# A change to a kernel

A Trainium2 kernel in raw Bass. Each change is traced through the code before it is run; then its result is given, and at the end why.

## The inputs

From the reference program:

~~~python
kernel_name = 'mk_adj_preln_d2_adj_r2_643c5d'
_drawn_inputs = setup_inputs
def setup_inputs(seed: int=0):
    np.random.seed(seed)
    _w = jnp.asarray
    def _rec_inputs():
        import jax
        import jax.numpy as jnp
        _gk = jax.random.key(seed)
        x = -0.000929 + 1 * jax.random.normal(jax.random.fold_in(_gk, 1), (4096, 128), jnp.float32)
        _w = (1.0 + jnp.arange(4096, dtype=jnp.float32)) ** (-0.5)
        _w = _w / _w.mean()
        _pij = jnp.clip(0.00195312 * _w[:, None] * _w[None, :], 0.0, 1.0)
        _a = jax.random.uniform(jax.random.fold_in(_gk, 2), (4096, 4096)) < _pij
        _a = jnp.logical_or(_a, jnp.eye(4096, dtype=bool))
        _af = _a.astype(jnp.float32)
        _af = _af * jax.random.uniform(jax.random.fold_in(_gk, 3), (4096, 4096), jnp.float32, 0.05, 1)
        adj = _af
        return (x, adj)
    x, adj = _rec_inputs()
    def _L0_gnn_setup():
        import jax, jax.numpy as jnp
        import numpy as np
        N, E, D = (4096, 4096, 128)
        key = jax.random.key(seed)
        k1, k2 = jax.random.split(key)
        X = jax.random.normal(k1, (N, D), dtype=jnp.float32)
        H = jax.random.uniform(k2, (N, E), dtype=jnp.float32)
        return {'X': X, 'H': H}
    _L0_gnn_all = _L0_gnn_setup()
    _L0_gnn_in = {k: v for k, v in _L0_gnn_all.items() if k in ()}
    del _L0_gnn_all
    def _L1_gnn_setup():
        import jax, jax.numpy as jnp
        import numpy as np
        N = 8192
        U = 128
        AVG_DEGREE = 32
        key = jax.random.key(seed)
        kx, ka, kw = jax.random.split(key, 3)
        x = jax.random.normal(kx, (N, U), dtype=jnp.float32)
        adj = (jax.random.uniform(ka, (N, N)) < AVG_DEGREE / N).astype(jnp.float32)
        W = jax.random.normal(kw, (U, U), dtype=jnp.float32) * 0.05
        b = jnp.zeros((U,), dtype=jnp.float32)
        return {'x': x, 'adj': adj, 'W': W, 'b': b}
    _L1_gnn_all = _L1_gnn_setup()
    _L1_gnn_in = {k: v for k, v in _L1_gnn_all.items() if k in ('W', 'b')}
    del _L1_gnn_all
    return {'x': x, 'adj': adj, 'L1_gnn_W': _L1_gnn_in['W'], 'L1_gnn_b': _L1_gnn_in['b']}
def setup_inputs(seed=0):
    import zlib
    import numpy as np
    out = dict(_drawn_inputs(seed))
    spreads = {'L1_gnn_b': (0.0, 0.1)}
    factors = {}
    for name, (base, spread) in spreads.items():
        noise = np.random.default_rng([zlib.crc32(name.encode()), seed]).standard_normal(out[name].shape)
        drawn = base * np.exp(spread * noise) if base else spread * noise
        out[name] = jnp.asarray(drawn.astype(out[name].dtype))
    for name, factor in factors.items():
        out[name] = (out[name] * factor).astype(out[name].dtype)
    return out
~~~

## The kernel

This version passes the check below. Lines that stand in the diff are not repeated here, as marked.

~~~python
import concourse.bass as bass
from concourse import mybir
from contextlib import ExitStack
P = 128
N = 4096
NT = N // P
EPS = 1e-5
FLT_MAX = 3.4028234663852886e38
SLAB = 256
SC = SLAB // P
RG = 8
NG = NT // RG
NS = N // SLAB
ITEMS = NS * NG
UNITS = 2
UT = RG // UNITS
RAW = 3
TRING = 6
LAG = 5
BODY = 12
TURNS = (ITEMS - NG) // BODY
POOL_UNITS = {(0, 1), (2, 1)}
HC = 2
GT = 4
N3G = NT // GT
SB = 32
QUARTERS = 4
QC = N // QUARTERS
BC = QC // (P // SB)
UC = 2
W3 = NT // UC
WQ = W3 // QUARTERS
# ... lines 33 to 39 stand in the diff
    x_tiles = x_in.rearrange("(t p) d -> p t d", p=P)
    out_tiles = out.rearrange("(t p) d -> p t d", p=P)
    adj_tiles = adj.rearrange("(t p) c -> p t c", p=P)
    adj_blocks = adj.rearrange("(t p) c -> p t c", p=SB)
    ctx = ExitStack()
    with ctx:
        def sb(name, shape, dt=f32, into=ctx):
            return into.enter_context(nc.sbuf_tensor(name, shape, dt))
        def ps(name, shape):
            return ctx.enter_context(nc.psum_tensor(name, shape, f32))
        def sem(name):
            return ctx.enter_context(nc.semaphore(name))
        x = sb("x", [P, NT, P])
        f_hi = sb("f_hi", [P, NT, P], f32r)
        f_lo = sb("f_lo", [P, NT, P], f32r)
        n1T = sb("n1T", [P, N])
        ident = sb("ident", [P, P])
        w = sb("w", [P, P])
        bias = sb("bias", [P, P])
        h2_hi = sb("h2_hi", [P, SC, P], f32r)
        h2_lo = sb("h2_lo", [P, SC, P], f32r)
        msgT = sb("msgT", [P, SLAB])
        u = sb("u", [P, 2, HC, P])
        degp = sb("degp", [P, BODY // NG, SC, NG])
        deg = sb("deg", [P, 5, SC])
        stats = sb("stats", [P, RG, 6])
        mv = sb("mv", [P, HC, 2])
        norm = sb("norm", [P, 4, HC])
        consts = sb("consts", [P, 3])
        mv0 = msgT[:, 0:2 * NT].rearrange("p (t two) -> p t two", two=2)
        norm0 = msgT[:, 2 * NT:6 * NT].rearrange("p (n t) -> p n t", n=4)
        UNIT = RG * P
        sweep1, sweep2 = ExitStack(), ExitStack()
        at_hi = sb("at_hi", [P, TRING * SC, UNIT], f32r, into=sweep1)
        at_lo = sb("at_lo", [P, TRING * SC, UNIT], f32r, into=sweep1)
        raw = sb("raw", [P, RAW, RG, SLAB], into=sweep1)
        a_hi = sb("a_hi", [P, UNITS, UT, SLAB], f32r, into=sweep1)
        a_lo = sb("a_lo", [P, UNITS, UT, SLAB], f32r, into=sweep1)
        sweep1.close()
# ... lines 79 to 85 stand in the diff
            raw3[n] = sb(f"raw3_{n}", [P, GROUP // SB, BC], into=sweep2)
        for n in (0, 1):
            turned[n] = sb(f"turned{n}", [P, UC, GROUP], into=sweep2)
        sweep2.close()
        t_ps = ps("t_ps", [P, 2, RG * P])
        p1_ps = ps("p1_ps", [P, 512])
        m_ps = ps("m_ps", [P, 512])
        p2_ps = ps("p2_ps", [P, 2, 512])
        x_loaded = [sem(f"x_loaded{n}") for n in range(4)]
        bias_loaded = sem("bias_loaded")
        consts_ready = sem("consts_ready")
        pool_const = sem("pool_const")
        raw_loaded = [sem(f"raw_loaded{n}") for n in range(RAW)]
        a_hi_ready = sem("a_hi_ready")
        a_lo_dve = sem("a_lo_dve")
        a_lo_pool = sem("a_lo_pool")
        p1_done = sem("p1_done")
        t_done = sem("t_done")
        at_hi_ready = sem("at_hi_ready")
        at_lo_ready = sem("at_lo_ready")
        p2_done = sem("p2_done")
        n1_summed = sem("n1_summed")
        msgT_copied = sem("msgT_copied")
        msg_turned = sem("msg_turned")
        norm_ready = sem("norm_ready")
# ... lines 111 to 117 stand in the diff
        xw_done = sem("xw_done")
        z_ready = sem("z_ready")
        silu_done = sem("silu_done")
        x1_ready = sem("x1_ready")
        raw3_loaded = [sem(f"raw3_loaded{n}") for n in range(QUARTERS)]
        t3_done = sem("t3_done")
        at3_hi_ready = sem("at3_hi_ready")
        at3_lo_dve = sem("at3_lo_dve")
        at3_lo_pool = sem("at3_lo_pool")
        m3_done = sem("m3_done")
        n2_copied = sem("n2_copied")
        y_ready = sem("y_ready")
        w_in_y_out = sem("w_in_y_out")
        block = ctx.enter_context(nc.Block())
        def per_item(i, j, rate, extra=0):
            return i * (BODY * rate) + (rate * j + extra)
        def slab_of(i, j):
            return i * (BODY // NG) + j // NG
        def lo_count(i, j, last_u, pool):
            def mine(g, n):
                return ((g, n) in POOL_UNITS) == pool
            per_slab = sum(mine(g, n) for g in range(NG) for n in range(UNITS))
            here = sum(mine(g, n) for g in range(NG) for n in range(UNITS)
                       if (g, n) <= (j % NG, last_u))
            return i * (per_slab * (BODY // NG)) + (per_slab * (j // NG) + here)
        def wait(eng, s, value):
            if not (isinstance(value, int) and value <= 0):
                eng.wait_ge(s, value)
        def wait_lo(eng, i, j, n):
            if (j % NG, n) in POOL_UNITS:
                eng.wait_ge(a_lo_pool, lo_count(i, j, n, True))
            else:
                eng.wait_ge(a_lo_dve, lo_count(i, j, n, False))
        def first_sweep(eng, item):
            for j in range(NG):
                item(0, j)
# ... lines 154 to 169 stand in the diff
                group(g, False, False)
            group(N3G - 1, False, True)
        def a_lo_unit(eng, i, j, n, done):
            eng.wait_ge(a_hi_ready, per_item(i, j, UNITS, n + 1))
            src = raw[:, j % RAW, n * UT:(n + 1) * UT, :]
            eng.tensor_tensor(a_lo[:, n], src, a_hi[:, n].bitcast(f32), ALU.subtract).then_inc(done, 1)
        @block.sync
        def _(sp):
            def load(i, j):
                if j >= RAW:
                    sp.wait_ge(p1_done, per_item(i, j - RAW, UNITS, UNITS))
                g = j % NG
# ... lines 182 to 188 stand in the diff
                        sp.wait_ge(*[(p1_done, ITEMS * UNITS), (p1_done, ITEMS * UNITS),
                                     (p2_done, 61 + 3), (p2_done, 63 + 3)][q])
                    else:
                        sp.wait_ge(t3_done, g * W3 + WQ * (q + 1 - QUARTERS))
                    for b in range(P // SB):
                        sp.dma_start(raw3[q][b * SB:(b + 1) * SB],
# ... lines 195 to 210 stand in the diff
                pe.matmul(out_ap, hi_w, hi_m, start=start, stop=False)
                pe.matmul(out_ap, hi_w, lo_m, start=False, stop=False)
                return pe.matmul(out_ap, lo_w, hi_m, start=False, stop=stop)
            def transposes(i, j):
                pe.wait_ge(raw_loaded[j % RAW], i * (16 * BODY // RAW) + 16 * (j // RAW + 1))
                for c in range(SC):
                    if j > 0:
                        pe.wait_ge(at_lo_ready, per_item(i, j, SC, SC + c - 1))
                    for t in range(RG):
                        mm = pe.transpose(t_ps[:, c, t * P:(t + 1) * P],
                                          raw[:, j % RAW, t, c * P:(c + 1) * P], ident[:, :])
                    mm.then_inc(t_done, 1)
            def turn_message(i, j):
                pe.wait_ge(msgT_copied, slab_of(i, j))
                for c in range(SC):
                    mm = pe.transpose(m_ps[:, c * P:(c + 1) * P], msgT[:, c * P:(c + 1) * P], ident[:, :])
                mm.then_inc(msg_turned, 1)
            def p1(i, j):
                if j % NG == 0:
                    wait(pe, msgT_copied, slab_of(i, j))
                for n in range(UNITS):
                    if j < NG and isinstance(i, int):
                        pe.wait_ge(h_ready, (j * RG + (n + 1) * UT) // HC)
                    pe.wait_ge(a_hi_ready, per_item(i, j, UNITS, n + 1))
                    wait_lo(pe, i, j, n)
                    for t in range(UT):
                        r = (j % NG) * RG + n * UT + t
# ... lines 238 to 252 stand in the diff
            for j in range(NG):
                transposes(0, j)
                p1(0, j)
            with pe.Fori(0, TURNS) as i:
                for j in range(NG, NG + BODY):
                    transposes(i, j)
                    if j % NG == 0:
                        turn_message(i, j)
                    p1(i, j)
                    p2(i, j - LAG, per_item(i, j, 1, -NG))
            def features_w(dst, nodes, done):
                for t in range(GT):
                    mm = pe.matmul(dst[:, t * P:(t + 1) * P], nodes(t), w[:, :], start=True, stop=True)
                mm.then_inc(done, 1)
            def xw(e):
                pe.wait_ge(n1_summed, ITEMS - 1 + e // 2)
# ... lines 269 to 296 stand in the diff
            xw(6)
            xw(7)
            def group(g, first, last):
                for j in range(W3):
                    m3(g, j, first)
                    if j == 2 and not first:
                        xw3(g - 1)
            second_sweep(pe, group)
# ... lines 305 to 317 stand in the diff
            def head(n):
# ... lines 319 to 325 stand in the diff
                    wait(act, p1_done, per_item(i, j, UNITS, n + 1 - UNITS))
                    act.activation(a_hi[:, n], raw[:, j % RAW, n * UT:(n + 1) * UT, :], ACT.Copy)\
                       .then_inc(a_hi_ready, 1)
                if j % NG == 1 and j > NG:
                    slab_relu(slab_of(i, j), per_item(i, j - 1, 1, -NG + 2))
                if j < NG:
                    for n in range(j * RG // HC, (j + 1) * RG // HC):
                        head(n)
                if j >= NG:
                    act.wait_ge(p2_done, per_item(i, j, 1, -NG + 1))
                for c in range(SC):
                    act.wait_ge(t_done, per_item(i, j, SC, c + 1))
                    act.activation(at_hi[:, (j % TRING) * SC + c, :], t_ps[:, c, :], ACT.Copy,
                                   accum_out=degp[:, (j // NG) % (BODY // NG), c, j % NG:j % NG + 1])\
                       .then_inc(at_hi_ready, 1)
                if j % NG == NG - 1:
                    act.wait_ge(p1_done, per_item(i, j, UNITS, UNITS))
                    wait(act, msg_turned, slab_of(i, j))
                    act.activation(msgT[:, :], p1_ps[:, 0:SLAB], ACT.Copy).then_inc(msgT_copied, 1)
            def slab_relu(s, p2_before):
                act.wait_ge(norm_ready, s + NG)
                act.wait_ge(h2_ready, s)
                act.wait_ge(p2_done, p2_before)
                relu(u[:, 1], u[:, 0], h2_hi, norm)
            first_sweep(act, item)
            slab_relu(NS, ITEMS - NG + 2)
# ... lines 352 to 365 stand in the diff
                x1_hi(e)
            for j in range(EARLY3):
                hi3(0, j)
            for e in range(4, 8):
                x1_hi(e)
            def group(g, first, last):
                for j in range(EARLY3 if first else 0, W3):
                    hi3(g, j)
                    if j == 1 and not first:
# ... lines 375 to 394 stand in the diff
                count = [0]
                def step(ins, between=lambda: None):
                    count[0] += 1
                    ins.then_inc(dve_step, 1)
# ... lines 399 to 407 stand in the diff
                step(ins)
# ... lines 409 to 415 stand in the diff
                tiles = slice(b * RG, (b + 1) * RG)
# ... lines 417 to 425 stand in the diff
                chain, count = chained((s - 1) * SLAB_STEPS + HEAD_STEPS)
                def step(ins, n=None):
                    chain(ins, (lambda: work(n)) if n is not None else lambda: None)
                dve.wait_ge(at_hi_ready, per_item(i, j, SC))
                dve.wait_ge(u_ready, s - 1 + NT // HC)
                total, inv, clamped, finite, inv_deg = (deg[:, n, :] for n in range(5))
                step(dve.tensor_reduce(total, degp[:, turn], AX.X, ALU.add), 0)
                step(dve.reciprocal(inv, total), 1)
                step(dve.tensor_scalar(clamped, inv, -FLT_MAX, FLT_MAX, ALU.max, ALU.min), 2)
                step(dve.tensor_tensor(finite, inv, clamped, ALU.is_equal), 3)
                step(dve.tensor_tensor(inv_deg, clamped, finite, ALU.mult), 4)
                dve.wait_ge(msg_turned, s)
                for c in range(SC):
                    row = x[:, bass.ds((s - 1) * SC + c, 1), :]
                    ins = dve.scalar_tensor_tensor(
                        out=u[:, 1, c:c + 1, :], in0=m_ps[:, c * P:(c + 1) * P].rearrange("p (a d) -> p a d", a=1),
                        scalar=inv_deg[:, c:c + 1], in1=row, op0=ALU.mult, op1=ALU.add)
                step(ins)
                for c in range(SC):
                    ins = dve.bn_stats(stats[:, c, :], u[:, 1, c])
                step(ins)
                dve.tensor_scalar(x[:, bass.ds((s - 1) * SC, SC), :], u[:, 1], 1.0, None, ALU.mult)
                for c in range(SC):
# ... lines 449 to 462 stand in the diff
                    head_statistics(j + 1)
                def work(n):
                    if n < UNITS and (j % NG, n) not in POOL_UNITS:
                        a_lo_unit(dve, i, j, n, a_lo_dve)
                    if n == UNITS and j < NG:
                        for chunk in range(j * RG // HC, (j + 1) * RG // HC):
                            head_split(chunk)
                    if n == UNITS and j >= NG:
                        sum_n1(j, per_item(i, j, 1, -NG))
                    if n > UNITS:
                        c = n - UNITS - 1
                        slot = (j % TRING) * SC + c
                        dve.wait_ge(at_hi_ready, per_item(i, j, SC, c + 1))
                        dve.tensor_tensor(at_lo[:, slot, :], t_ps[:, c, :], at_hi[:, slot, :].bitcast(f32),
                                          ALU.subtract).then_inc(at_lo_ready, 1)
                if j % NG == 0 and j > 0:
                    slab_norm(i, j, work)
                else:
                    for n in range(UNITS + 1 + SC):
                        work(n)
            first_sweep(dve, item)
            slab_norm(0, ITEMS, lambda n: None)
            dve.wait_ge(bias_loaded, 16)
            sum_n1(ITEMS, ITEMS - NG)
            sum_n1(ITEMS + 1, ITEMS - NG + 1)
            def add_bias(src, dst, done):
                four = "p (t d) -> p t d"
                dve.tensor_tensor(dst.rearrange(four, d=P), src.rearrange(four, d=P),
                                  bias[:, :].rearrange("p (a d) -> p a d", a=1).to_broadcast([P, GT, P]),
                                  ALU.add).then_inc(done, 1)
            def turn3(g, j):
                if j % WQ == 0:
# ... lines 495 to 521 stand in the diff
                        residual(g - 1)
# ... lines 523 to 534 stand in the diff
        def _(pool):
# ... lines 536 to 549 stand in the diff
                pool.tensor_tensor(dst[:, 1], stat[:, :, 0], minus, ALU.mult).then_inc(pool_step, 1)
                pool.wait_ge(pool_step, before + 1)
                pool.tensor_tensor(dst[:, 2], dst[:, 0], power, ALU.pow).then_inc(pool_step, 1)
                pool.wait_ge(pool_step, before + 2)
                pool.tensor_tensor(dst[:, 3], dst[:, 1], dst[:, 2], ALU.mult).then_inc(norm_ready, 1)
            def head(b):
# ... lines 556 to 561 stand in the diff
                scale_shift(mv, norm, HC, (NG + s - 1) * 2)
                pool.wait_ge(u_ready, s + NT // HC)
                pool.tensor_tensor(h2_lo[:, :, :], u[:, 0], h2_hi[:, :, :].bitcast(f32), ALU.subtract)\
                    .then_inc(h2_ready, 1)
            def item(i, j):
                if j == 0:
                    head(0)
                if j < NG - 1:
                    head(j + 1)
# ... lines 571 to 576 stand in the diff
            split_h2(0, ITEMS)
# ... lines 578 to 591 stand in the diff
    import numpy as _np
    import concourse.bacc as _bacc
    from concourse import mybir as _mybir
    from concourse.bass_utils import run_bass_kernel_spmd as _run
    nc = _bacc.Bacc("TRN2", target_bir_lowering=False, num_devices=1)
    arrays, args = {}, []
    for name in _INS:
        a = _np.ascontiguousarray(inputs[name])
        arrays[f"in_{name}_dram"] = a
        args.append(nc.dram_tensor(f"in_{name}_dram", a.shape, _mybir.dt.from_np(a.dtype), kind="ExternalInput").ap())
    args.append(nc.dram_tensor("out_dram", (N, P), _mybir.dt.float32, kind="ExternalOutput").ap())
    build(nc, *args)
    r = _run(nc, [arrays], core_ids=[0])
    return r.results[0]["out_dram"]
~~~

## The check

Each version is built for the chip and then run in the instruction-level simulator with its race detector on. The run must end, and the outputs must be finite and agree with the reference within bounds. A version can fail by a data race, a semaphore race, a deadlock, NaN or inf, wrong values, a read of memory that it has not written, or a refusal by the build. The simulator fills memory that was never written with NaN and refuses most reads of bytes that still belong to an earlier tile. The race detector takes semaphore waits and drains, with what follows from them, as order. Queue order serves between TensorE's matmuls and transposes, except in the row-tile case below; on another engine it does not order a compute instruction's write after an earlier compute instruction's read, whatever the distance. It also counts as data races, when nothing orders them, two engines on one PSUM bank and 32-partition quadrant, reads included; two matmuls from different row tiles of one tiling mode into one bank and quadrant; and two Pool instructions in which different Q7 cores both read or both write the same 16 partitions, the cores being counted from each operand's start partition. A wait on an engine's compute instruction covers its earlier compute instructions. Most reads of SBUF or PSUM bytes last written under another tensor's name are refused, padding included.

## Change 1, to the kernel above

~~~diff
--- before.py
+++ after.py
@@ -33,7 +33,8 @@
 RING3 = 4
 GROUP = GT * P
 EARLY3 = 2
-DVE_LO3 = (2, 5, 8, 11, 14)
+WHOLE3 = (4, 9, 14)
+POOL_ROWS = 336
 def build(nc, x_in, adj, w_in, b_in, out):
     f32, f32r = mybir.dt.float32, mybir.dt.float32r
     ALU, ACT, AX = mybir.AluOpType, mybir.ActivationFunctionType, mybir.AxisListType
@@ -79,7 +80,7 @@
         raw3 = {n: sb(f"raw3_{n}", [P, GROUP // SB, BC], into=sweep2) for n in (2, 3)}
         at3_hi = sb("at3_hi", [P, RING3, UC, GROUP], f32r, into=sweep2)
         turned = {n: sb(f"turned{n}", [P, UC, GROUP], into=sweep2) for n in (2, 3)}
-        z1 = sb("z1", [P, 2, GROUP], into=sweep2)
+        tail = sb("tail", [P, 2, GROUP], into=sweep2)
         spare = sb("spare", [P, 5, UNIT], into=sweep2)
         at3_lo = sb("at3_lo", [P, RING3, UC, GROUP], f32r, into=sweep2)
         for n in (0, 1):
@@ -111,7 +112,9 @@
         u_ready = sem("u_ready")
         mv_ready = sem("mv_ready")
         pool_step = sem("pool_step")
+        h_hi_ready = sem("h_hi_ready")
         h_ready = sem("h_ready")
+        n1_zeroed = sem("n1_zeroed")
         h2_ready = sem("h2_ready")
         dve_step = sem("dve_step")
         act_step = sem("act_step")
@@ -154,16 +157,21 @@
             with eng.Fori(0, TURNS) as i:
                 for j in range(NG, NG + BODY):
                     item(i, j)
-        def lo3_count(g, j, dve):
-            mine = [n for n in range(W3) if (n in DVE_LO3) == dve]
-            return g * len(mine) + sum(n <= j for n in mine)
-        def ring3_free(eng, g, j):
-            if not (isinstance(g, int) and g * W3 + j < RING3):
+        def split_count(g, j):
+            return g * (W3 - len(WHOLE3)) + sum(n <= j and n not in WHOLE3 for n in range(W3))
+        def turned_free(eng, g, j):
+            if isinstance(g, int) and g * W3 + j < RING3:
+                return
+            back = (j - RING3) % W3
+            if back in WHOLE3:
                 eng.wait_ge(m3_done, g * W3 + (j - RING3 + 1))
-        def lo3_unit(eng, g, j, done):
-            eng.wait_ge(at3_hi_ready, g * W3 + (j + 1))
-            eng.tensor_tensor(at3_lo[:, j % RING3], turned[j % RING3][:, :, :],
-                              at3_hi[:, j % RING3].bitcast(f32), ALU.subtract).then_inc(done, 1)
+            else:
+                eng.wait_ge(at3_lo_pool, split_count(g, j - RING3) if j >= RING3
+                            else split_count(g - 1, back))
+        def lo3_part(eng, g, j, rows, done):
+            eng.wait_ge(at3_hi_ready, split_count(g, j))
+            eng.tensor_tensor(at3_lo[:, j % RING3, :, rows], turned[j % RING3][:, :, rows],
+                              at3_hi[:, j % RING3, :, rows].bitcast(f32), ALU.subtract).then_inc(done, 1)
         def second_sweep(eng, group):
             group(0, True, False)
             with eng.Fori(1, N3G - 1) as g:
@@ -182,7 +190,15 @@
                 sp.dma_start(raw[:, j % RAW],
                              adj_tiles[:, g * RG:(g + 1) * RG, bass.ds(slab_of(i, j) * SLAB, SLAB)])\
                   .then_inc(raw_loaded[j % RAW], 16)
-            first_sweep(sp, load)
+            for j in range(NG):
+                rows = slice(j * RG, (j + 1) * RG)
+                sp.dma_start(x[:, rows], x_tiles[:, rows]).then_inc(x_loaded[j], 16)
+                if j < RAW:
+                    load(0, j)
+            load(0, RAW)
+            with sp.Fori(0, TURNS) as i:
+                for j in range(NG, NG + BODY):
+                    load(i, j)
             def group(g, first, last):
                 for q in range(QUARTERS):
                     if first:
@@ -195,16 +211,7 @@
                                      adj_blocks[:, bass.ds(g * (GROUP // SB), GROUP // SB),
                                                 q * QC + b * BC:q * QC + (b + 1) * BC])\
                           .then_inc(raw3_loaded[q], 16)
-                if not first:
-                    store(g - 1)
-            def store(g):
-                sp.wait_ge(y_ready, g + 1)
-                sp.dma_start(out_tiles[:, bass.ds(g * GT, GT), :],
-                             n1T[:, 512:1024].rearrange("p (t d) -> p t d", d=P))\
-                  .then_inc(w_in_y_out, 16)
             second_sweep(sp, group)
-            store(N3G - 1)
-            sp.wait_ge(w_in_y_out, 16 * (N3G + 1))
         @block.tensor
         def _(pe):
             def three(out_ap, hi_w, lo_w, hi_m, lo_m, start, stop):
@@ -238,15 +245,16 @@
                         mm = three(p1_ps[:, 0:SLAB], f_hi[:, r], f_lo[:, r], a_hi[:, n, t], a_lo[:, n, t],
                                    r == 0, r == NT - 1)
                     mm.then_inc(p1_done, 1)
-            def p2(i, j, run):
+            def p2(i, j, run, dst=p2_ps, back=1):
                 pe.wait_ge(h2_ready, slab_of(i, j) + 2)
                 pe.wait_ge(at_lo_ready, per_item(i, j, SC, 2 * SC))
-                pe.wait_ge(n1_summed, run + 1)
+                pe.wait_ge(n1_summed, run + 2 - back)
+                halves = dst if dst is p2_ps else dst.rearrange("p (h n) -> p h n", h=2)
                 for half in range(2):
                     cols = slice(half * 512, (half + 1) * 512)
                     for c in range(SC):
                         slot = (j % TRING) * SC + c
-                        mm = three(p2_ps[:, half, :], h2_hi[:, c], h2_lo[:, c],
+                        mm = three(halves[:, half], h2_hi[:, c], h2_lo[:, c],
                                    at_hi[:, slot, cols], at_lo[:, slot, cols], c == 0, c == SC - 1)
                 mm.then_inc(p2_done, 1)
             pe.wait_ge(consts_ready, 1)
@@ -269,28 +277,38 @@
                 wait(pe, z_ready, e - 1)
                 features_w([p1_ps, m_ps][e % 2], lambda t: n1T[:, (e * GT + t) * P:(e * GT + t + 1) * P], xw_done)
             def m3(g, j, first):
-                if j in DVE_LO3:
-                    pe.wait_ge(at3_lo_dve, lo3_count(g, j, True))
-                else:
-                    pe.wait_ge(at3_lo_pool, lo3_count(g, j, False))
                 if first:
                     pe.wait_ge(x1_ready, j // 2 + 1)
                 if j == 0 and not first:
                     pe.wait_ge(n2_copied, g)
-                for c in range(UC):
-                    mm = three(p2_ps[:, 0, :], f_hi[:, UC * j + c], f_lo[:, UC * j + c],
-                               at3_hi[:, j % RING3, c], at3_lo[:, j % RING3, c],
-                               j == 0 and c == 0, j == W3 - 1 and c == UC - 1)
+                acc, start, stop = p2_ps[:, 0, :], j == 0, j == W3 - 1
+                if j in WHOLE3:
+                    pe.wait_ge(t3_done, g * W3 + (j + 1))
+                    for c in range(UC):
+                        mm = pe.matmul(acc, n1T[:, (UC * j + c) * P:(UC * j + c + 1) * P],
+                                       turned[j % RING3][:, c], start=False, stop=False)
+                else:
+                    pe.wait_ge(at3_hi_ready, split_count(g, j))
+                    for c in range(UC):
+                        pe.matmul(acc, f_hi[:, UC * j + c], at3_hi[:, j % RING3, c],
+                                  start=start and c == 0, stop=False)
+                        pe.matmul(acc, f_lo[:, UC * j + c], at3_hi[:, j % RING3, c], start=False, stop=False)
+                    pe.wait_ge(at3_lo_dve, split_count(g, j))
+                    pe.wait_ge(at3_lo_pool, split_count(g, j))
+                    for c in range(UC):
+                        mm = pe.matmul(acc, f_hi[:, UC * j + c], at3_lo[:, j % RING3, c],
+                                       start=False, stop=stop and c == UC - 1)
                 mm.then_inc(m3_done, 1)
             def xw3(g):
                 pe.wait_ge(n2_copied, g + 1)
                 pe.wait_ge(z_ready, g + 8)
-                features_w(p1_ps, lambda t: n1T[:, t * P:(t + 1) * P], xw_done)
+                features_w(p1_ps, lambda t: tail[:, 0, t * P:(t + 1) * P], xw_done)
             pe.wait_ge(w_in_y_out, 16)
             turn_message(0, ITEMS)
             p2(0, ITEMS - LAG, ITEMS - NG)
+            pe.wait_ge(at_lo_ready, (ITEMS + 1) * SC)
             for g in range(NG):
-                p2(0, ITEMS - NG + g, ITEMS - NG + 1 + g)
+                p2(0, ITEMS - NG + g, ITEMS - NG + 1 + g, dst=[t_ps[:, 0, :], p2_ps][g % 2], back=2)
                 if g >= 1:
                     xw(2 * g - 2)
                     xw(2 * g - 1)
@@ -305,13 +323,11 @@
             xw3(N3G - 1)
         @block.scalar
         def _(act):
-            for n in range(4):
-                act.dma_start(x[:, n * 8:(n + 1) * 8], x_tiles[:, n * 8:(n + 1) * 8]).then_inc(x_loaded[n], 16)
             act.dma_start(w[:, :], w_in).then_inc(w_in_y_out, 16)
             act.dma_start(bias[:, :], b_in.rearrange("(a d) -> a d", a=1).to_broadcast([P, P])).then_inc(bias_loaded, 16)
             def relu(src, dst, hi, scale_shift):
                 for t in range(HC):
-                    for to in (dst, hi):
+                    for to in (dst,) if hi is None else (dst, hi):
                         ins = act.activation(to[:, t], src[:, t], ACT.Relu, bias=scale_shift[:, 3, t:t + 1],
                                              scale=scale_shift[:, 2, t:t + 1])
                 ins.then_inc(u_ready, 1)
@@ -319,7 +335,7 @@
                 act.wait_ge(norm_ready, n * HC // RG + 1)
                 wait(act, h_ready, n - 1)
                 tiles = slice(n * HC, (n + 1) * HC)
-                relu(x[:, tiles], u[:, n % 2], f_hi[:, tiles], norm0[:, :, tiles])
+                relu(x[:, tiles], u[:, n % 2], None, norm0[:, :, tiles])
             def item(i, j):
                 act.wait_ge(raw_loaded[j % RAW], i * (16 * BODY // RAW) + 16 * (j // RAW + 1))
                 for n in range(UNITS):
@@ -352,14 +368,17 @@
             act.wait_ge(p1_done, ITEMS * UNITS)
             def x1_hi(e):
                 act.wait_ge(z_ready, e + 1)
-                z = z1[:, e % 2]
+                z = n1T[:, e * GROUP:(e + 1) * GROUP]
                 act.activation(z, z, ACT.Silu).then_inc(act_step, 1)
                 act.wait_ge(act_step, e + 1)
                 act.activation(f_hi[:, e * GT:(e + 1) * GT], z.rearrange("p (t d) -> p t d", d=P), ACT.Copy)\
                    .then_inc(silu_done, 1)
             def hi3(g, j):
+                if j in WHOLE3:
+                    return
                 act.wait_ge(t3_done, g * W3 + (j + 1))
-                ring3_free(act, g, j)
+                if not (isinstance(g, int) and g * W3 + j < RING3):
+                    act.wait_ge(m3_done, g * W3 + (j - RING3 + 1))
                 act.activation(at3_hi[:, j % RING3], turned[j % RING3][:, :, :], ACT.Copy)\
                    .then_inc(at3_hi_ready, 1)
             for e in range(4):
@@ -375,20 +394,28 @@
                         copy_n2(g - 1)
                     if j == 6 and not first:
                         silu3(g - 1)
+                    if j == 11 and not first:
+                        store(g - 1)
+            def store(g):
+                act.wait_ge(y_ready, g + 1)
+                act.dma_start(out_tiles[:, bass.ds(g * GT, GT), :],
+                              tail[:, 1].rearrange("p (t d) -> p t d", d=P)).then_inc(w_in_y_out, 16)
             def copy_n2(g):
                 act.wait_ge(m3_done, (g + 1) * W3)
-                act.wait_ge(x1_ready, 8)
+                act.wait_ge(p2_done, 63 + 3)
                 act.wait_ge(xw_done, g + 8)
-                act.activation(n1T[:, 0:512], p2_ps[:, 0, :], ACT.Copy).then_inc(n2_copied, 1)
+                act.activation(tail[:, 0], p2_ps[:, 0, :], ACT.Copy).then_inc(n2_copied, 1)
             def silu3(g):
                 act.wait_ge(z_ready, g + 9)
-                z = n1T[:, 512:1024]
+                z = tail[:, 1]
                 act.activation(z, z, ACT.Silu).then_inc(silu_done, 1)
             second_sweep(act, group)
             copy_n2(N3G - 1)
             silu3(N3G - 1)
+            store(N3G - 1)
+            act.wait_ge(w_in_y_out, 16 * (N3G + 1))
         SLAB_STEPS = 7
-        HEAD_STEPS = 1 + NG
+        HEAD_STEPS = NG
         @block.vector
         def _(dve):
             def chained(base):
@@ -399,9 +426,6 @@
                     between()
                     dve.wait_ge(dve_step, base + count[0])
                 return step, count
-            dve.memset(n1T[:, :], 0.0).then_inc(dve_step, 1)
-            dve.memset(p2_ps[:, :, :], 0.0).then_inc(p2_done, 1)
-            dve.wait_ge(dve_step, 1)
             def statistics(step, src, dst, n):
                 for t in range(n):
                     ins = dve.bn_stats(stats[:, t, :], src[:, t])
@@ -409,7 +433,7 @@
                 for t in range(n):
                     ins = dve.bn_aggr(dst[:, t, :], stats[:, t, :])
                 ins.then_inc(mv_ready, 1)
-            head_step, head_count = chained(1)
+            head_step, head_count = chained(0)
             def head_statistics(b):
                 dve.wait_ge(x_loaded[b], 16)
                 wait(dve, mv_ready, b)
@@ -417,9 +441,7 @@
                 statistics(head_step, x[:, tiles], mv0[:, tiles], RG)
             def head_split(n):
                 dve.wait_ge(u_ready, n + 1)
-                tiles = slice(n * HC, (n + 1) * HC)
-                dve.tensor_tensor(f_lo[:, tiles], u[:, n % 2], f_hi[:, tiles].bitcast(f32), ALU.subtract)\
-                   .then_inc(h_ready, 1)
+                dve.tensor_copy(f_hi[:, n * HC:(n + 1) * HC], u[:, n % 2]).then_inc(h_hi_ready, 1)
             def slab_norm(i, j, work):
                 s = slab_of(i, j)
                 turn = (j // NG - 1) % (BODY // NG)
@@ -449,14 +471,17 @@
                     ins = dve.bn_aggr(mv[:, c, :], stats[:, c, :])
                 ins.then_inc(mv_ready, 1)
                 assert count[0] == SLAB_STEPS
-            def sum_n1(j, run):
+            def sum_n1(j, run, src=None):
                 dve.wait_ge(p2_done, run + 1)
                 g = (j - 6) % NG
                 rows = n1T[:, g * QC:(g + 1) * QC].rearrange("p (m b c) -> p b m c", b=P // SB, c=SB)
-                new = p2_ps[:, :, :].rearrange("p h n -> p (h n)").rearrange("p (b m c) -> p b m c", b=P // SB, c=SB)
+                new = (p2_ps[:, :, :].rearrange("p h n -> p (h n)") if src is None else src).rearrange("p (b m c) -> p b m c", b=P // SB, c=SB)
                 dve.tensor_tensor(rows, new, rows, ALU.add)\
                    .then_inc(n1_summed, 1)
             def item(i, j):
+                if j == NG - 1:
+                    dve.memset(p2_ps[:, :, :], 0.0).then_inc(p2_done, 1)
+                    dve.wait_ge(n1_zeroed, 1)
                 if j == 0:
                     head_statistics(0)
                 if j < NG - 1:
@@ -495,27 +520,31 @@
                     dve.wait_ge(raw3_loaded[j // WQ], (g + 1) * 16 * (P // SB))
                 if isinstance(g, int) and g == 0 and j == 2:
                     dve.wait_ge(p2_done, 63 + 3)
-                ring3_free(dve, g, j)
+                turned_free(dve, g, j)
                 m = (j % WQ) * UC
                 src = raw3[j // WQ][:, :, m * SB:(m + UC) * SB].rearrange("p t (m c) -> p m t c", c=SB)
                 dst = turned[j % RING3][:, :, :].rearrange("p m (t r) -> p m t r", r=SB)
                 dve.transpose(dst, src).then_inc(t3_done, 1)
+            def lo3_dve(g, j):
+                if j not in WHOLE3:
+                    lo3_part(dve, g, j, slice(POOL_ROWS, GROUP), at3_lo_dve)
             for g in range(NG):
-                sum_n1(ITEMS + 2 + g, ITEMS - NG + 2 + g)
+                sum_n1(ITEMS + 2 + g, ITEMS - NG + 2 + g, [t_ps[:, 0, :], None][g % 2])
                 if g == NG - 2:
                     for j in range(EARLY3):
                         turn3(0, j)
-                if g == 0:
-                    dve.wait_ge(p2_done, 61 + 3)
+                    for j in range(EARLY3 - 1):
+                        lo3_dve(0, j)
                 for e in (2 * g, 2 * g + 1):
                     dve.wait_ge(xw_done, e + 1)
-                    wait(dve, x1_ready, e - 1)
-                    add_bias([p1_ps, m_ps][e % 2][:, :], z1[:, e % 2], z_ready)
+                    add_bias([p1_ps, m_ps][e % 2][:, :], n1T[:, e * GROUP:(e + 1) * GROUP], z_ready)
             def group(g, first, last):
                 for j in range(EARLY3 if first else 0, W3):
                     turn3(g, j)
-                    if j - 1 in DVE_LO3:
-                        lo3_unit(dve, g, j - 1, at3_lo_dve)
+                    if j > 0:
+                        lo3_dve(g, j - 1)
+                    elif not first:
+                        lo3_dve(g - 1, W3 - 1)
                     if j == 5 and not first:
                         bias3(g - 1)
                     if j == 9 and not first:
@@ -523,12 +552,13 @@
             def bias3(g):
                 dve.wait_ge(xw_done, g + 9)
                 dve.wait_ge(w_in_y_out, g * 16 + 16)
-                add_bias(p1_ps[:, :], n1T[:, 512:1024], z_ready)
+                add_bias(p1_ps[:, :], tail[:, 1], z_ready)
             def residual(g):
                 dve.wait_ge(silu_done, g + 9)
-                y = n1T[:, 512:1024].rearrange("p (t d) -> p t d", d=P)
+                y = tail[:, 1].rearrange("p (t d) -> p t d", d=P)
                 dve.tensor_tensor(y, y, x[:, bass.ds(g * GT, GT), :], ALU.add).then_inc(y_ready, 1)
             second_sweep(dve, group)
+            lo3_dve(N3G - 1, W3 - 1)
             bias3(N3G - 1)
             residual(N3G - 1)
         @block.gpsimd
@@ -536,14 +566,16 @@
             for n, value in enumerate((EPS, -1.0, -0.5)):
                 pool.memset(consts[:, n:n + 1], value)
             pool.memset(ident[:, :], 0.0).then_inc(pool_const, 1)
-            last = (TRING - 1) * SC
-            pool.memset(at_hi[:, last:last + SC, :].bitcast(f32), 0.0)
-            pool.memset(at_lo[:, last:last + SC, :].bitcast(f32), 0.0).then_inc(at_lo_ready, SC)
-            pool.memset(h2_hi[:, :, :].bitcast(f32), 0.0)
-            pool.memset(h2_lo[:, :, :].bitcast(f32), 0.0).then_inc(h2_ready, 1)
             pool.wait_ge(pool_const, 1)
             pool.affine_select(out=ident[:, :], in_=ident[:, :], compare_op=ALU.not_equal, fill=1.0,
                                base=0, pattern=[[-1, P]], channel_multiplier=1).then_inc(consts_ready, 1)
+            pool.memset(h2_hi[:, :, :].bitcast(f32), 0.0)
+            pool.memset(h2_lo[:, :, :].bitcast(f32), 0.0).then_inc(at_lo_ready, SC)
+            def zeros():
+                last = (TRING - 1) * SC
+                pool.memset(at_hi[:, last:last + SC, :].bitcast(f32), 0.0)
+                pool.memset(at_lo[:, last:last + SC, :].bitcast(f32), 0.0).then_inc(h2_ready, 1)
+                pool.memset(n1T[:, :], 0.0).then_inc(n1_zeroed, 1)
             def scale_shift(stat, dst, n, before):
                 eps, minus, power = (consts[:, m:m + 1].to_broadcast([P, n]) for m in range(3))
                 pool.tensor_tensor(dst[:, 0], stat[:, :, 1], eps, ALU.add)
@@ -556,6 +588,11 @@
                 pool.wait_ge(mv_ready, b + 1)
                 tiles = slice(b * RG, (b + 1) * RG)
                 scale_shift(mv0[:, tiles], norm0[:, :, tiles], RG, 2 * b)
+            def head_lo(n):
+                pool.wait_ge(h_hi_ready, n + 1)
+                tiles = slice(n * HC, (n + 1) * HC)
+                pool.tensor_tensor(f_lo[:, tiles], u[:, n % 2], f_hi[:, tiles].bitcast(f32), ALU.subtract)\
+                    .then_inc(h_ready, 1)
             def split_h2(i, j):
                 s = slab_of(i, j)
                 pool.wait_ge(mv_ready, s + NG)
@@ -571,6 +608,11 @@
                 for n in range(UNITS):
                     if (j % NG, n) in POOL_UNITS:
                         a_lo_unit(pool, i, j, n, a_lo_pool)
+                if j < NG:
+                    for n in range(j * RG // HC, (j + 1) * RG // HC):
+                        head_lo(n)
+                if j == NG - 1:
+                    zeros()
                 if j % NG == 0 and j > 0:
                     split_h2(i, j)
             first_sweep(pool, item)
@@ -578,14 +620,20 @@
             def x1_lo(e):
                 pool.wait_ge(silu_done, e + 1)
                 at = slice(e * GT, (e + 1) * GT)
-                pool.tensor_tensor(f_lo[:, at], z1[:, e % 2].rearrange("p (t d) -> p t d", d=P),
+                pool.tensor_tensor(f_lo[:, at], n1T[:, e * GROUP:(e + 1) * GROUP].rearrange("p (t d) -> p t d", d=P),
                                    f_hi[:, at].bitcast(f32), ALU.subtract).then_inc(x1_ready, 1)
-            for e in range(8):
+            def lo3_pool(g, j):
+                if j not in WHOLE3:
+                    lo3_part(pool, g, j, slice(0, POOL_ROWS), at3_lo_pool)
+            for e in range(4):
+                x1_lo(e)
+            for j in range(EARLY3):
+                lo3_pool(0, j)
+            for e in range(4, 8):
                 x1_lo(e)
             def group(g, first, last):
-                for j in range(W3):
-                    if j not in DVE_LO3:
-                        lo3_unit(pool, g, j, at3_lo_pool)
+                for j in range(EARLY3 if first else 0, W3):
+                    lo3_pool(g, j)
             second_sweep(pool, group)
 _INS = ["x", "adj", "L1_gnn_W", "L1_gnn_b"]
 def kernel(**inputs):
~~~

### Trace

1. Hunks in order.
 - `WHOLE3 = (4, 9, 14)` and `POOL_ROWS = 336` replace `DVE_LO3`.
 - `z1` becomes `tail`, same shape. `h_hi_ready` and `n1_zeroed` are new.
 - `split_count`, `turned_free` and `lo3_part` replace `lo3_count`, `ring3_free` and `lo3_unit`. They touch `turned`, `at3_hi`, `at3_lo`.
 - SP takes over the x loads; the stores move to ACT.
 - `p2` gains `dst` and `back`; the tail alternates `t_ps[:, 0]` and `p2_ps`.
 - `m3` gets an f32 path (`n1T` by `turned`) and a split path. `xw3` reads `tail`.
 - The head relu writes only `u`; DVE copies `f_hi`, Pool makes `f_lo`.
 - `x1_hi`, `add_bias` and `x1_lo` work in place in `n1T`.
 - The `n1T` memset moves to Pool, the `p2_ps` memset to DVE item 3. `HEAD_STEPS` is 4.
 - Both DVE and Pool now run low parts for each non-whole j.

2. Startup counts. Pool adds SC = 2 to `at_lo_ready` after the `h2` memsets and 1 to `h2_ready` in `zeros()`. The first `p2` is j = 4, at item -1: `slab_of(0, -1) + 2` is 1, so it waits for `h2_ready` 1 and `at_lo_ready` per_item(0, -1, 2, 4) = 2. The slot of item -1 is 5 mod 6, exactly what `zeros()` fills. The `h2` memsets precede it on Pool, and the wait covers them. `transposes(0, 1)` with c = 0 needs `at_lo_ready` 3: DVE can supply only 2 before that, so Pool's 2 are needed. Closed.

3. Is `n1T` zero before the first sum? DVE waits `n1_zeroed` 1 at j = 3, ahead of `sum_n1` at j = 4. That sum waits `p2_done` 1, the memset on `p2_ps`. PE's run 0 then waits `n1_summed` 1. Dropping the memset step makes the head chain base 0 with NG = 4 steps, and `HEAD_STEPS = NG` agrees.

4. Head split. `head(n)` writes `u[:, n % 2]` after `h_ready` n-1, which is Pool's `head_lo(n-2)`. That one waited `h_hi_ready` n-1, so both readers of that `u` half are done. PE's `h_ready` wait covers `f_lo`, and through Pool's wait `f_hi`. Closed.

5. Tail of sweep 1. `sum_n1` with run r adds the product of PE run r-1. Run 61 goes to `t_ps[:, 0]`, run 62 to `p2_ps` after `n1_summed` 62 (the sum of run 60), run 63 to `t_ps` after 63, run 64 to `p2_ps` after 64. DVE passes `t_ps` for g = 0 and 2. `at_lo_ready` ends at 2 + 64·2 = 130 = `(ITEMS + 1) * SC`, so the last readers of `t_ps` are finished. `t_ps[:, 0]` fills two 2 KiB banks; the halves are one bank each. No bank is shared by PE and DVE at one time.

6. Does the in-place `n1T` hold? Columns of e = 2g, 2g+1 lie in quarter g, and `sum_n1(ITEMS + 2 + g)` fills quarter (60 + g) mod 4 = g. `xw_done` e+1 orders the bias write after PE's read. `m3` in the first group waits `x1_ready`, behind Silu. `tail` is first written after `p2_done` 66 and shares the size of `z1`. The f32 matmul has both operands f32, as `features_w` has.

7. Early low parts. `lo3_dve(0, 0)` runs at g = 2, after `sum_n1` waited `p2_done` 65. It needs `at3_hi_ready` 1, which ACT gives after `x1_hi(0..3)`, needing `z_ready` 4; DVE made those in g = 0 and 1. Pool has the same order, 4 then 2 early parts. No cycle.

8. `at3_hi` and `at3_lo` reuse. `hi3(g, j)` waits `m3_done` for j-4, and both low parts wait for that high part. When j-4 is whole, the older user j-8 is covered too. Closed.

9. Reuse of `turned`. Slot j % 4 is read by ACT (high), Pool (columns 0 to 335), DVE (columns 336 to 511) and, for whole units, PE. `turned_free` for a non-whole j-4 waits only `at3_lo_pool`. Pool's part waited for the high part, so Pool and ACT reads are covered. Is DVE's own read `turned[j % RING3][:, :, rows]` covered before `dve.transpose(dst, src)` rewrites the slot? Queue order on DVE does not order a write after an earlier read under the stated detector.

10. An indirect cover exists. DVE's order is turn3(j-3), lo(j-4), turn3(j-2), lo(j-3), turn3(j-1), lo(j-2), turn3(j). lo(j-2) waits for `at3_hi` of j-2, and ACT had waited `t3_done` of turn3(j-2), which follows lo(j-4). So for an ordinary j-2, for example j = 7 with lo(5), lo(3) is ordered before the write. This closes most j.

11. When j-2 is in `WHOLE3`, `lo3_dve` and its wait disappear. Take g = 0, j = 6, slot 2. DVE runs turn3(2), lo(1), turn3(3), lo(2), turn3(4), lo(3), turn3(5), nothing for 4, turn3(6).
 - lo(3) waited `at3_hi_ready` 4; ACT's `hi3(0, 3)` waited `t3_done` 4, turn3(3), which covers only up to lo(1). With index 3 < RING3 it has no `m3_done` wait.
 - turn3(4), (5), (6) wait `at3_lo_pool` 1, 2, 3. Pool's part 2 waited `at3_hi_ready` 3, hence `t3_done` 3. That is earlier still.
 - turn3(4) waits `raw3_loaded[1]`; the first-group load waits on `p1_done`.
 - `bias3` is skipped with `first`.
 Nothing orders lo(2), reading `turned[2][:, :, 336:512]`, before turn3(6), writing all of `turned[2]`.

12. Would later groups repair it? At j = 6, `bias3(g-1)` waits `xw_done`, and PE's `xw3` follows `m3(g, 2)`, which waited `at3_lo_dve`; that one closes. At j = 11, slot 3, lo(7) must be covered: lo(8) waited `at3_hi` 8, hence turn3(8), covering lo(6) only, and its `m3_done` is unit 4. `residual` at j = 9 waits on `silu_done`, whose ACT instruction sits near j = 6. The pool wait for unit 7 reaches turn3(7). So lo(7) against turn3(11) is open in every group. The step from j = 15 to the next j = 0 is the same: lo(12) against the new turn3(0), and its `raw3_loaded[0]` goes back only to unit 3 of the previous group.

13. The removed wait is what mattered: the old `ring3_free` made DVE wait `m3_done` for j-4, and `m3` had waited for every low part of that unit. The new wait names only Pool's share.

14. The stores on ACT: `y_ready` precedes them, and `bias3` waits `w_in_y_out` g·16 + 16 before rewriting `tail[:, 1]`. The end wait is 16·9. Closed.

15. Weighing: startup, tail and counts hold, and no cycle appears. The missing order in step 11 is structural, independent of timing, and first met in group 0 at j = 6 between two Vector instructions on `turned2`. The values would probably be right, yet a data race report is the forecast.

Verdict before the run: it fails with a data race (chance of passing: 10 in 100).

### Result

The version deadlocked.

~~~text
DeadlockException: Deadlock detected!
simulate(): machine quiescent with 14 timeline(s) still parked — deadlock:
  Core 0: PL waits for DVE, DVE waits for PL.
  The program has branches, so an instruction said to be still to come may never run.
  Core 0: PL is stuck at I-3513 (TensorTensor, kernel.py:594): h_hi_ready (Sem125) is 12 and must be >= 13. DVE I-2744 (TensorCopy, kernel.py:444) would add 1, but comes 3 instructions after I-2739, where DVE is stuck; 3 more instructions would add to it.
  Core 0: DVE is stuck at I-2739 (EventSemaphore, 
~~~

## Trying a fix

`PL` stands in `head_lo(12)`, where `h_hi_ready` is 12 and must be 13. `head_split(12)` on DVE would supply it, three instructions after I-2739. The DVE entry is cut, but the position fits `dve.wait_ge(n1_zeroed, 1)`, which the change put at the head of item 3, before `work(UNITS)`. Pool reaches `zeros()` only after `head_lo(12)` to `head_lo(15)`, so each engine waits for the other. The wait must stand after the splits and before the first `sum_n1` and `u[:, 1]` write of item 4. The end of item 3 does both and keeps Pool's `u` reads covered. Step 11's unordered read of `turned` lies behind it: `turned_free` must also await DVE's own share, `at3_lo_dve`.

~~~diff
--- before.py
+++ after.py
@@ -167,6 +167,7 @@
                 eng.wait_ge(m3_done, g * W3 + (j - RING3 + 1))
             else:
-                eng.wait_ge(at3_lo_pool, split_count(g, j - RING3) if j >= RING3
-                            else split_count(g - 1, back))
+                for done in (at3_lo_pool, at3_lo_dve):
+                    eng.wait_ge(done, split_count(g, j - RING3) if j >= RING3
+                                else split_count(g - 1, back))
         def lo3_part(eng, g, j, rows, done):
             eng.wait_ge(at3_hi_ready, split_count(g, j))
@@ -482,5 +483,4 @@
                 if j == NG - 1:
                     dve.memset(p2_ps[:, :, :], 0.0).then_inc(p2_done, 1)
-                    dve.wait_ge(n1_zeroed, 1)
                 if j == 0:
                     head_statistics(0)
@@ -506,4 +506,6 @@
                     for n in range(UNITS + 1 + SC):
                         work(n)
+                if j == NG - 1:
+                    dve.wait_ge(n1_zeroed, 1)
             first_sweep(dve, item)
             slab_norm(0, ITEMS, lambda n: None)
~~~

DVE now issues all four splits of item 3 before it waits, so Pool can finish `head_lo(15)` and run `zeros()`. The added `at3_lo_dve` wait asks for the part of unit j - 4, which DVE always issues before `turn3(j)`, across groups too, so it cannot lock and it orders the read before the rewrite. No semaphore count changes. The remaining risk is a race or a value error in the reworked tail that the deadlock hid. Chance of passing: 80 in 100.

The patched version passed the check.

The run confirms that the first sweep no longer locks and that the patched version ends race-free with values in bounds; it was not run on a chip. The patch cures the cycle. The `at3_lo_dve` wait was not tested alone, so the pass does not prove that the detector would have reported step 11's race. One condition in the plan was redundant: the `u[:, 1]` write does not itself need the wait before it. `slab_norm` waits for `msg_turned` before that write, and this leads back through `msgT_copied` and `p1_done` to PE's wait for `h_ready` 16, hence to `head_lo(15)`. Only the splits before it and the first `sum_n1` after it bound its place. The patch gives up only DVE's freedom to start a transpose before its own low part of that slot has finished.

## Why change 1 failed

The rule, from the code and the message, is that an engine cannot pass a blocked wait to reach the increment which its partner needs. Before the change, DVE itself cleared `n1T` and waited on its own `dve_step`, so the zeros of `n1T` needed nothing from Pool. The wait is unsatisfiable on a chip too: the Trainium skill's page "Debugging Trainium Hangs" lists unsatisfiable semaphore waits as a cause of hangs.

The trace in hindsight. Step 3 stopped short. It recorded "DVE waits `n1_zeroed` 1 at j = 3, ahead of `sum_n1` at j = 4" and checked only that the zeros come early enough, never what Pool must finish before signalling. Step 4 followed the same head chain for `u` reuse and also skipped it. Step 2 counted the increment in `zeros()` and called the startup counts closed without asking what Pool must pass to reach that call. Step 15's "no cycle appears" is therefore false, and so is its statement that the startup holds. The verdict was right that the version fails, but wrong in its kind: it named a data race, and the run deadlocked.

Steps 9 to 13 hold on recount: the `turned` slots lack an order between DVE's low part and the later transpose, first at unit 6 of group 0. The failing run stopped in the first sweep, before that point, and the patched version has the missing wait, so no run has shown a race report there.

To carry over. When a step, such as an initialisation, moves to another engine behind a new semaphore, list everything the signalling engine waits for before its increment, directly or through a third engine. Check that none of it is produced after the new wait on the waiting engine.
